# A change to a kernel

A Trainium2 kernel in Tile for eight cores. Each change is traced through the code before it is run; then its result is given, and at the end why.

## The inputs

From the reference program:

~~~python
kernel_name = 'mk_seq_preln_d2_jaxref_r8_e9e58f'
~~~

The reference program's inputs, by name, type and shape, before any split over the cores:

~~~text
L0_attn_x: bfloat16 [16, 256, 128]
L0_attn_Wq: bfloat16 [128, 128]
L0_attn_bq: bfloat16 [128]
L0_attn_Wk: bfloat16 [128, 128]
L0_attn_bk: bfloat16 [128]
L0_attn_Wv: bfloat16 [128, 128]
L0_attn_bv: bfloat16 [128]
L0_attn_Wg: bfloat16 [128, 128]
L0_attn_bg: bfloat16 [128]
L0_attn_Wo: bfloat16 [128, 128]
L0_attn_bo: bfloat16 [128]
L0_attn_gamma: bfloat16 [128]
L0_attn_beta: bfloat16 [128]
L0_ffn_gate_w: bfloat16 [128, 64]
L0_ffn_gate_b: bfloat16 [64]
L0_ffn_w1: bfloat16 [64, 128, 512]
L0_ffn_b1: bfloat16 [64, 512]
L0_ffn_w2: bfloat16 [64, 512, 128]
L0_ffn_b2: bfloat16 [64, 128]
L1_attn_W_kv_down: bfloat16 [128, 128]
L1_attn_W_k_up: bfloat16 [128, 128]
L1_attn_W_v_up: bfloat16 [128, 128]
L1_attn_W_q: bfloat16 [128, 128]
L1_attn_W_q_rope: bfloat16 [128, 32]
L1_attn_W_k_rope: bfloat16 [128, 32]
L1_attn_W_o: bfloat16 [128, 128]
L1_ffn_Wr: bfloat16 [8, 128]
L1_ffn_W1: bfloat16 [8, 512, 128]
L1_ffn_W2: bfloat16 [8, 128, 256]
~~~

## The kernel

This version passes the check below. Parts that the changes do not touch are left out, as marked.

~~~python
import numpy as np
import ml_dtypes
import concourse.tile as tile
import concourse.bass as bass
from concourse import mybir
BF = mybir.dt.bfloat16
H = mybir.dt.float16
I32 = mybir.dt.int32
F = mybir.dt.float32
U32 = mybir.dt.uint32
ACT = mybir.ActivationFunctionType
ALU = mybir.AluOpType
# ... lines 13 to 26 left out
def _tables():
# ... lines 28 to 33 left out
    parts["M1"] = np.where(p[None, :] > p[:, None], -1e30, 0.0)
    parts["M2"] = np.where(p[:, None] > p[None, :], -1e30, 0.0)
# ... lines 36 to 38 left out
    for h in SMALL:
        if h == 0:
            gm.append((s == t).astype(np.float64))
        else:
            gm.append(((s // (2 * h) == t // (2 * h)) & (s % (2 * h) < h) & (t % (2 * h) >= h)).astype(np.float64))
# ... lines 44 to 54 left out
    parts["iota"] = np.broadcast_to(np.arange(64.0), (128, 64))
# ... lines 56 to 63 left out
    for k, v in parts.items():
        order[k] = (off, v.shape[1])
        off += v.shape[1]
        arrs.append(v)
# ... lines 68 to 70 left out
    fp["base"] = np.broadcast_to(512.0 * (eg // 8) + 256.0 * (eg % 2) + (eg % 8) // 2 - 3.0, (128, 64))
    r = p % 64
    hm = np.zeros((128, 4))
    for hh in range(4):
        hm[:, hh] = np.where(r < 32, (r // 8 == hh), 1.0)
    fp["hm"] = hm
# ... lines 77 to 87 left out
    for k, v in fp.items():
        forder[k] = (off, v.shape[1])
        off += v.shape[1]
        farrs.append(v)
    ft = np.concatenate(farrs, axis=1).astype(np.float32)
    sel = (np.arange(8)[None, :] < np.arange(8)[:, None]).astype(np.float32)
    hb = np.repeat(hm[:, :, None], 256, axis=2).reshape(128, 1024).astype(np.float16)
    hneg = -hb
    return bt, order, ft, forder, sel, hb, hneg
def kernel(tc, ins, outs):
    nc = tc.nc
    V, S, G, T, D = nc.vector, nc.scalar, nc.gpsimd, nc.tensor, nc.sync
# ... lines 100 to 105 left out
    with tc.sbuf_pool(name="sb", bufs=1) as sb, \
         tc.sbuf_pool(name="wk", bufs=2) as wk, \
         tc.psum_pool(name="pa", bufs=8) as pa, \
         tc.tile_pool(name="dr", bufs=1, space=bass.MemoryType.DRAM) as dr:
        def b1(name, dt=F, n=512):
            return pa.tile([128, n], dt, name=name, tag="b1")
        def mm(out, lhsT, rhs, start=True, stop=True, **kw):
            return T.matmul(out, lhsT=lhsT, rhs=rhs, start=start, stop=stop, skip_group_check=True, **kw)
# ... lines 114 to 124 left out
        def load_col(k, eng=D):
            t = sb.tile([128, 1], BF, name="c_" + k)
            eng.dma_start(out=t[:], in_=ins[k][:].unsqueeze(1))
            return t
        def load_row(k, eng=D):
            n = ins[k].shape[-1]
            t = sb.tile([1, n], BF, name="r_" + k)
            eng.dma_start(out=t[:], in_=ins[k][:].unsqueeze(0))
# ... lines 133 to 174 left out
        Wo1 = load_w("L1_attn_W_o")
# ... lines 176 to 183 left out
        HB = sb.tile([128, 4, 256], H, name="HB")
        D.dma_start(out=HB[:].rearrange("p h k -> p (h k)"), in_=hb_d[:, :])
        KMG = [sb.tile([128, 2, 2, 4, 256], H, name=f"KMG{b}") for b in range(2)]
        for b in range(2):
            for i in range(2):
                for xy in range(2):
                    o_ = slice(64 - 64 * i, 128 - 64 * i)
                    D.dma_start(out=KMG[b][o_, i, xy].rearrange("p h k -> p (h k)"), in_=hn_d[o_, :])
# ... lines 192 to 196 left out
        def warm(func, src):
            S.activation(wsink[:], src, func)
        warm(ACT.Sigmoid, mhalf[0:1, 0:1])
        identH = sb.tile([128, 128], H, name="identH")
        identF = sb.tile([128, 128], F, name="identF")
        def stats(src, name, tiles=(0, 1, 2, 3), off=0):
            nt = len(tiles)
            st = wk.tile([128, nt, 6], F, name=name + "_st", tag=f"st{nt}")
            mv = sb.tile([128, nt, 2], F, name=name + "_mv")
            rs = sb.tile([128, nt], F, name=name + "_rs")
            for j, c in enumerate(tiles):
                V.bn_stats(out=st[:, j, :], in_=src[:, c, :])
            for j in range(nt):
                V.bn_aggr(out=mv[:, j, :], in_=st[:, j, :])
            V.tensor_scalar(out=rs[:], in0=mv[:, :, 1], scalar1=1e-5, scalar2=None, op0=ALU.add)
            G.tensor_tensor(out=rs[:], in0=rs[:], in1=mhalf[:, 0:nt], op=ALU.pow)
            return mv, rs
        def norm1(dst, src, mv, rs, j):
            V.tensor_scalar(out=dst, in0=src, scalar1=mv[:, j, 0:1], scalar2=rs[:, j:j + 1], op0=ALU.subtract, op1=ALU.mult)
        def transpose2(dst, src2, name, eng=None):
            p = pa.tile([128, 256], H, name=name + "_p", tag="b1")
            for c in range(2):
                T.transpose(p[:, c * 128:(c + 1) * 128], src2[:, c, :], identH[:])
            (eng or S.copy)(dst, p[:])
        QKL_ = sb.tile([128, 5120], H, name="QKL", tag="big")
        QKL = QKL_[:].rearrange("p (l z t) -> p l z t", l=5, z=2)
        for li in range(3):
            G.memset(QKL[:, li], 0.0)
# ... lines 225 to 229 left out
        mv0, rs0 = stats(xs, "ln0")
        V.tensor_copy(identH[:], ident)
# ... lines 232 to 242 left out
        G.tensor_tensor(out=xnbo[:], in0=xn[:], in1=bo[:].unsqueeze(1).broadcast_to([128, 4, 128]), op=ALU.add)
# ... lines 244 to 253 left out
        V.tensor_scalar(out=QK[:, 1, :], in0=pk[:], scalar1=bk[:], scalar2=None, op0=ALU.add)
        pv = b1("pv")
        mm(pv[:], ones[0:1, :], bv[:].unsqueeze(1).broadcast_to([1, 4, 128]), True, False)
# ... lines 257 to 259 left out
        def halves(ap, h):
            return ap.rearrange("p (n two h) -> p n two h", two=2, h=h)
        psm = [b1(f"psm{z}", n=384) for z in range(2)]
        msk = [sb.tile([128, 3, 128], H, name=f"msk{z}") for z in range(2)]
        def small(h):
            li = SMALL.index(h)
            pv_ = psm[li // 3][:].rearrange("p (l c t) -> p l c t", l=3, c=4)
            for b in range(16):
                i, c = b % 4, b // 4
                sl = slice(32 * b, 32 * b + 32)
                kk = QK[:, 1, sl] if h <= 1 else QKL[:, li - 1, 1, sl]
                qq = QK[:, 0, sl] if h == 0 else QKL[:, li - 1, 0, sl]
                mm(pv_[32 * i:32 * i + 32, li % 3, c, :], kk, qq, tile_position=(0, 32 * i))
        def mask3(z):
            gm = C("gm").rearrange("p (z l t) -> p z l t", z=2, l=3)[:, z].unsqueeze(2).broadcast_to([128, 3, 4, 32])
            V.tensor_tensor(out=msk[z][:].rearrange("p l (c t) -> p l c t", c=4),
                            in0=psm[z][:].rearrange("p (l c t) -> p l c t", l=3, c=4), in1=gm, op=ALU.mult)
# ... lines 277 to 279 left out
        for h in [1, 2, 4, 8, 16, 32, 64, 128]:
# ... lines 281 to 291 left out
            if h < 128:
                nx = RS2 if h == 1 else wk.tile([128, 2, 512], F, name=f"RS{2 * h}", tag="RS", bufs=3)
                nR, nS = halves(nx[:, 0, :], h), halves(nx[:, 1, :], h)
                V.tensor_tensor(out=nR[:, :, 1, :], in0=R_[:, :, 1, :], in1=R_[:, :, 0, h - 1:h].broadcast_to([128, nb, h]), op=ALU.mult)
                S.copy(nR[:, :, 0, :], R_[:, :, 0, :])
                if h == 1:
                    S.copy(nS[:, :, 0, :], R_[:, :, 1, :])
                else:
                    V.tensor_tensor(out=nS[:, :, 0, :], in0=S_[:, :, 0, :], in1=R_[:, :, 1, h - 1:h].broadcast_to([128, nb, h]), op=ALU.mult)
                    S.copy(nS[:, :, 1, :], S_[:, :, 1, :])
            if h > 1:
                G.tensor_tensor(out=halves(Kd, h)[:, :, 0, :], in0=k_[:, :, 0, :], in1=S_[:, :, 0, :], op=ALU.mult)
            qe = G if h in (4, 16, 64) else V
            qe.tensor_tensor(out=halves(Qd, h)[:, :, 1, :], in0=q_[:, :, 1, :], in1=R_[:, :, 1, :], op=ALU.mult)
            if h == 1:
                S.copy(vsb[:].rearrange("p c d -> p (c d)"), pv[:])
            if h <= 16:
                small(h)
            if h == 4:
                mask3(0)
                ba = sb.tile([128, 128], H, name="ba")
                V.tensor_tensor(out=ba[:], in0=msk[0][:, 0, :], in1=msk[0][:, 1, :], op=ALU.add)
                V.tensor_tensor(out=ba[:], in0=ba[:], in1=msk[0][:, 2, :], op=ALU.add)
# ... lines 315 to 318 left out
        V.tensor_tensor(out=bb[:], in0=msk[1][:, 0, :], in1=msk[1][:, 1, :], op=ALU.add)
        V.tensor_tensor(out=ba[:], in0=ba[:], in1=msk[1][:, 2, :], op=ALU.add)
        bav, bbv = (t[:].rearrange("p (c t) -> p c t", c=4) for t in (ba, bb))
        for i in range(4):
            r_ = slice(32 * i, 32 * i + 32)
            V.tensor_tensor(out=ATd[r_, :, r_], in0=bav[r_], in1=bbv[r_], op=ALU.add)
# ... lines 325 to 333 left out
        S.mul(ATd[0:32, :, 32:64], pbv[0:32, :, 32:64], 0.125)
        S.mul(ATd[64:96, :, 96:128], pbv[64:96, :, 96:128], 0.125)
        S.mul(ATd[0:64, :, 64:128], pbv[0:64, :, 64:128], 0.125)
# ... lines 337 to 340 left out
        S.mul(ATx[:].rearrange("p a b -> p (a b)"), px[:, 0:256], 0.125)
# ... lines 342 to 345 left out
        for a in range(2):
            po = b1(f"po{a}", n=256)
            for c in (2 * a, 2 * a + 1):
                cs = slice((c % 2) * 128, (c % 2) * 128 + 128)
# ... lines 350 to 352 left out
            hs = slice(256 * a, 256 * a + 256)
            S.mul(oT[:, hs], po[:], 0.125)
# ... lines 355 to 357 left out
            V.scalar_tensor_tensor(out=y[:, 2 * a:2 * a + 2].rearrange("p c d -> p (c d)"), in0=py[:], scalar=64.0,
                                   in1=xnbo[:, 2 * a:2 * a + 2].rearrange("p c d -> p (c d)"), op0=ALU.mult, op1=ALU.add)
        ln1 = []
        for a in range(2):
            tl = (2 * a, 2 * a + 1)
            mv, rs = stats(y, f"ln1{a}", tl)
            ln1.append(rs)
            for j, c in enumerate(tl):
                V.scalar_tensor_tensor(out=yt[:, c, :], in0=y[:, c, :], scalar=mv[:, j, 0:1], in1=gam[:], op0=ALU.subtract, op1=ALU.mult)
# ... lines 367 to 372 left out
        G.tensor_tensor(out=xpb[:], in0=xs[:], in1=bet[:].unsqueeze(1).broadcast_to([128, 4, 128]), op=ALU.add)
        plgs = []
        for a in range(2):
            plg = b1(f"plg{a}", n=128)
            mm(plg[:], ones[0:1, :], gb[:].unsqueeze(1).broadcast_to([1, 2, 64]), True, False)
            plgs.append(plg)
        for a in range(2):
            tl = (2 * a, 2 * a + 1)
            for j, c in enumerate(tl):
                V.scalar_tensor_tensor(out=x1[:, c, :], in0=yt[:, c, :], scalar=ln1[a][:, j:j + 1], in1=xpb[:, c, :], op0=ALU.mult, op1=ALU.add)
            mv, rs = stats(x1, f"ln2{a}", tl)
            for j, c in enumerate(tl):
                norm1(x2b[:, c, :], x1[:, c, :], mv, rs, j)
            transpose2(x2T[:, 256 * a:256 * a + 256], x2b[:, 2 * a:2 * a + 2, :], f"x2T{a}")
            plg = plgs[a]
            for j, c in enumerate(tl):
                mm(plg[:, j * 64:(j + 1) * 64], x2T[:, c * 128:(c + 1) * 128], gw[:], False, j == 1)
            for j, c in enumerate(tl):
                V.max(out=mx[:, c, :], in_=plg[:, j * 64:(j + 1) * 64])
            V.tensor_tensor(out=Mk[:, :, 2 * a:2 * a + 2, :].rearrange("p s c e -> p c s e"), in0=plg[:].rearrange("p (c s e) -> p c s e", c=2, e=8),
                            in1=mx[:, 2 * a:2 * a + 2, 2:3].unsqueeze(2).broadcast_to([128, 2, 8, 8]), op=ALU.is_ge)
            S.copy(lg[:, 2 * a:2 * a + 2, :].rearrange("p c e -> p (c e)"), plg[:])
# ... lines 395 to 401 left out
        pt = pa.tile([128, 512], BF, name="pt", tag="b1")
        T.transpose(pt[:, 0:128], Wd[:], ident)
        T.transpose(pt[:, 128:136], Wr[:], ident[0:8, 0:8])
        WdT = sb.tile([128, 136], BF, name="WdT")
        S.copy(WdT[:], pt[:, 0:136])
# ... lines 407 to 411 left out
        S.copy(WKV[:], pc[:, 0:288])
        ptw = pa.tile([128, 1024], BF, name="ptw", tag="b1")
        for c in range(4):
            T.transpose(ptw[:, c * 128:(c + 1) * 128], w1f[:, c, :], ident)
        for c in range(2):
            T.transpose(ptw[:, 512 + c * 128:512 + (c + 1) * 128], w2f[:, c * 128:(c + 1) * 128], ident)
        WTm = sb.tile([128, 768], BF, name="WTm")
        S.copy(WTm[:], ptw[:, 0:768])
        WE = sb.tile([128, 8, 768], BF, name="WE")
# ... lines 421 to 423 left out
        with tc.collective(replica_groups=GROUPS, shared_outs=[xall[:], Mall[:], call[:], WE[:]], sems=4) as cc:
# ... lines 425 to 429 left out
            i3 = cc.remote_dma_broadcast_einops(WE[:], WTm[:], remote_sem=s3, repeat="R p f -> S p R f")
# ... lines 431 to 433 left out
            cc.wait_inc(s3, i3, acquire=[WE[:]])
# ... lines 435 to 437 left out
        for z in range(2):
# ... lines 439 to 443 left out
            S.copy(Wb[:, 4 * z:4 * z + 4], pwv[0:32])
# ... lines 445 to 448 left out
        V.tensor_tensor(out=SE[:, 1, :], in0=pp[0:32, :], in1=tot[:], op=ALU.add)
        Pb = sb.tile([32, 8], BF, name="Pb")
        V.tensor_scalar(out=Pb[:], in0=SE[:, 0, :], scalar1=100.0, scalar2=None, op0=ALU.min)
        AB = sb.tile([32, 2, 8, 64], BF, name="AB", tag="s2d")
        iota32 = C("iota", 32).unsqueeze(1).broadcast_to([32, 8, 64])
        for z in range(2):
            V.tensor_tensor(out=AB[:, z], in0=iota32, in1=SE[:, z].unsqueeze(2).broadcast_to([32, 8, 64]), op=ALU.is_ge)
        och = sb.tile([32, 8, 64], BF, name="och")
        V.tensor_tensor(out=och[:], in0=AB[:, 0], in1=AB[:, 1], op=ALU.subtract)
        pG = b1("pG")
        for e in range(8):
            mm(pG[:, 64 * e:64 * e + 64], Wb[:, e, :], och[:, e, :], True, False)
            mm(pG[:, 64 * e:64 * e + 64], Pb[:, e:e + 1].broadcast_to([32, 128]), och[:, e, :], False, True)
        Lt = sb.tile([128, 8, 64], BF, name="Lt")
        V.tensor_tensor(out=Lt[:], in0=pG[:].rearrange("p (e s) -> p e s", e=8),
                        in1=C("iota").unsqueeze(1).broadcast_to([128, 8, 64]), op=ALU.is_le)
# ... lines 465 to 475 left out
        V.tensor_scalar(out=tix[:], in0=pr[:], scalar1=4095.0, scalar2=None, op0=ALU.min)
        xg = sb.tile([128, 4, 128], H, name="xg")
        xrows = xall[:].rearrange("r p c d -> (r p c) d")
        for j in range(4):
            G.indirect_dma_start(out=xg[:, j, :], out_offset=None, in_=xrows,
# ... lines 481 to 485 left out
        mm(pcu[:], selh[:].broadcast_to([8, 128]), call[:].unsqueeze(1).broadcast_to([8, 4, 64]), True, False)
# ... lines 487 to 493 left out
        V.tensor_tensor(out=dl[:], in0=mx3[:, 0:3], in1=mx3[:, 0:1].broadcast_to([128, 3, 4]), op=ALU.subtract)
# ... lines 495 to 500 left out
        for q in range(4):
            ph = b1(f"ph{q}")
            mm(ph[:], eb1[:], ident[0:32, 8 * q:8 * q + 8].unsqueeze(2).broadcast_to([32, 8, 64]), True, False)
            phs.append(ph)
        def second(j):
            js = slice(128 * j, 128 * j + 128)
# ... lines 507 to 512 left out
            V.tensor_copy(ysb[:, js], pyy[:])
        with tc.manual_schedule(engines={mybir.EngineType.PE}):
            for j in range(4):
                js = slice(128 * j, 128 * j + 128)
                pxj = pa.tile([128, 128], H, name="pxj", tag="b1")
                T.transpose(pxj[:], xg[:, j, :], identH[:])
                V.tensor_copy(xbT[:, js], pxj[:])
                if j >= 2:
                    second(j - 2)
                for jj in range(8):
                    e, hc = 2 * j + jj // 4, jj % 4
                    mm(phs[j][:, 64 * jj:64 * jj + 64], ew1[:, e, hc * 128:(hc + 1) * 128], xbT[:, 64 * e:64 * e + 64], False, jj == 7)
                S.activation(hT[:, 8 * j:8 * j + 8, :].rearrange("p a b -> p (a b)"), phs[j][:], ACT.Gelu)
            second(2)
            second(3)
        yall = dr.tile([8, 128, 4, 128], H, name="yall")
        yv = yall[:].rearrange("r p c d -> p r (c d)")
        with tc.collective(replica_groups=GROUPS, shared_outs=[yall[:]], sems=1) as cc:
            (s0,) = cc.sems
            inc = 0
            for z in range(2):
                zs = slice(256 * z, 256 * z + 256)
                inc += cc.remote_dma_broadcast_einops(yv[:, :, zs], ysb[:, zs], remote_sem=s0, repeat="R p f -> S p R f")
            cc.wait_inc(s0, inc, acquire=[yall[:]])
        warm(ACT.Exp, ysb[0:1, 511:512])
        vld = sb.tile([128, 4, 64], F, name="vld")
        V.tensor_scalar(out=vld[:].rearrange("p c e -> p (c e)"), in0=pcu[:], scalar1=64.5, scalar2=None, op0=ALU.is_le)
        slot = sb.tile([128, 4, 64], F, name="slot")
        V.tensor_scalar(out=slot[:].rearrange("p c e -> p (c e)"), in0=pcu[:], scalar1=4.0, scalar2=None, op0=ALU.mult)
        V.tensor_tensor(out=slot[:], in0=slot[:], in1=CF("base").unsqueeze(1).broadcast_to([128, 4, 64]), op=ALU.add)
        V.tensor_tensor(out=slot[:], in0=slot[:], in1=vld[:], op=ALU.mult)
        oh = sb.tile([128, 3, 4, 64], F, name="oh")
        for k in range(3):
            V.tensor_tensor(out=oh[:, k], in0=lg[:], in1=mx[:, :, k:k + 1].broadcast_to([128, 4, 64]), op=ALU.is_equal)
            V.tensor_tensor(out=oh[:, k], in0=oh[:, k], in1=slot[:], op=ALU.mult)
        rix = sb.tile([128, 3, 4], F, name="rix")
        V.tensor_reduce(out=rix[:], in_=oh[:], op=ALU.add, axis=AX.X)
        gv = sb.tile([128, 3, 4], F, name="gv")
        V.tensor_scalar(out=gv[:], in0=rix[:], scalar1=0.5, scalar2=None, op0=ALU.is_ge)
        rixu = sb.tile([128, 3, 4], U32, name="rixu")
        V.tensor_scalar(out=rixu[:], in0=rix[:], scalar1=-1.0, scalar2=0.0, op0=ALU.add, op1=ALU.max)
        om = sb.tile([128, 3, 4], F, name="om")
        V.tensor_scalar(out=om[:], in0=sg[:], scalar1=-1.0, scalar2=1.0, op0=ALU.mult, op1=ALU.add)
        V.reciprocal(out=om[:], in_=om[:])
        V.tensor_tensor(out=sg[:], in0=sg[:], in1=om[:], op=ALU.mult)
        sm = sb.tile([128, 4], F, name="sm")
        V.tensor_reduce(out=sm[:], in_=sg[:].rearrange("p k c -> p c k"), op=ALU.add, axis=AX.X)
        V.reciprocal(out=sm[:], in_=sm[:])
        V.tensor_tensor(out=gv[:], in0=gv[:], in1=sg[:], op=ALU.mult)
        V.tensor_tensor(out=gv[:], in0=gv[:], in1=sm[:].unsqueeze(1).broadcast_to([128, 3, 4]), op=ALU.mult)
        WP = sb.tile([128, 6, 128], H, name="WP")
        V.memset(WP[:, 4:6, :], 0.0)
        def wp(lo, hi):
            return WP[:, lo:hi, :].rearrange("p x (i s) -> p x i s", i=2)
        for lo, wm, wr in ((0, Wq1[:], Wqr[:]), (2, WKV[:, 0:128], WKV[:, 256:288])):
            S.copy(wp(lo, lo + 2)[:, :, :, 0:32], wm.rearrange("p (x i s) -> p x i s", x=2, i=2))
            S.copy(wp(lo, lo + 2)[:, :, :, 32:64], wr.unsqueeze(1).unsqueeze(1).broadcast_to([128, 2, 2, 32]))
            z = 4 + lo // 2
            S.copy(wp(z, z + 1)[:, 0, :, 48:64], wr[:, 0:16].unsqueeze(1).broadcast_to([128, 2, 16]))
            S.mul(wp(z, z + 1)[:, 0, :, 32:48], wr[:, 16:32].unsqueeze(1).broadcast_to([128, 2, 16]), -1.0)
        V.tensor_copy(identF[:], ident)
        yrows = yall[:].rearrange("r p c d -> (r p c) d")
        x2 = sb.tile([128, 4, 128], F, name="x2", tag="s2a")
        ygs = {}
        def fetch(c):
            ygs[c] = sb.tile([128, 3, 128], H, name=f"yg{c}")
            for k in range(3):
                G.indirect_dma_start(out=ygs[c][:, k, :], out_offset=None, in_=yrows,
                                     in_offset=bass.IndirectOffsetOnAxis(ap=rixu[:, k, c:c + 1], axis=0))
        def combine(c):
            for k in range(3):
                V.scalar_tensor_tensor(out=x2[:, c, :], in0=ygs[c][:, k, :], scalar=gv[:, k, c:c + 1],
                                       in1=(x1 if k == 0 else x2)[:, c, :], op0=ALU.mult, op1=ALU.add)
        NB = 2
        SC = float(1.0 / np.sqrt(40.0))
        x3 = sb.tile([128, 4, 128], F, name="x3", tag="s2b")
        okm = sb.tile([128, 2, 2, 16], BF, name="okm")
        QG = [sb.tile([128, 2, 2, 256], H, name=f"QG{b}") for b in range(NB)]
        KX = [sb.tile([128, 2, 256], H, name=f"KX{b}") for b in range(NB)]
        va = [sb.tile([128, 2, 16, 9], H, name=f"va{b}") for b in range(NB)]
# ... lines 593 to 666 stand in the diff
        def scores(b, items):
            for kt, xy, i in items:
                nq = 2 - kt
                n = 4 // nq
                w = wtile(kt, xy, i)
                for z in range(nq):
                    ps_ = b1("st")
                    o = ps_[:].rearrange("p (h q) -> p h q", h=n)
                    mm(o[:, :, 0:128], ident, C("M2").unsqueeze(1).broadcast_to([128, n, 128]), True, False)
                    for g in range(n):
                        mm(o[:, g, :], KMG[b][:, i, xy, n * z + g, kt * 128:kt * 128 + 128], QG[b][:, i, xy, kt * 128:256], False, True)
                    S.activation(w[:, n * z:n * z + n, :], o, ACT.Exp, scale=SC)
                WT[b][kt, xy, i] = w
        def attend_max(b):
            NEG = wk.tile([128, 2, 128], BF, name="NEG", tag="NEG")
            NMT = wk.tile([128, 2, 128], BF, name="NMT", tag="NMT")
            V.memset(NEG[:], 0.0)
            for qt in range(2):
                for xy, i in GRP:
                    rows = slice(64 * i, 64 * i + 64)
                    co = 64 * i + 4 * xy
                    for kt in range(qt + 1):
                        ps_ = b1("sc")
                        o = ps_[:].rearrange("p (h k) -> p h k", h=4)
                        diag = kt == qt
                        mm(o, QG[b][rows, i, xy, qt * 128:qt * 128 + 128], KMG[b][rows, i, xy, :, kt * 128:kt * 128 + 128], True, not diag,
                           tile_position=(64 * i, 0))
                        if diag:
                            mm(o, ident, C("M1").unsqueeze(1).broadcast_to([128, 4, 128]), False, True)
                        n4 = wk.tile([128, 4], F, name=f"n4{kt}", tag=f"n4{kt}")
                        V.tensor_reduce(out=n4[:], in_=o, op=ALU.max, axis=AX.X, negate=True)
                        if kt == 0:
                            first = n4
                    if qt == 0:
                        V.tensor_copy(NEG[:, qt, co:co + 4], n4[:])
                    else:
                        V.tensor_tensor(out=NEG[:, qt, co:co + 4], in0=n4[:], in1=first[:], op=ALU.min)
                pn = pa.tile([128, 128], BF, name="pn", tag="b1")
                T.transpose(pn[:], NEG[:, qt, :], ident)
                V.tensor_copy(NMT[:, qt, :], pn[:])
            Wt = {}
            for kt in range(2):
                for xy, i in GRP:
                    rows = slice(64 * i, 64 * i + 64)
                    tp = (64 * i, 0)
                    nq = 2 - kt
                    w = wtile(kt, xy, i)
                    for qi in range(nq):
                        qt = kt + qi
                        ps_ = b1("st")
                        o = ps_[:].rearrange("p (h q) -> p h q", h=4)
                        diag = qt == kt
                        if diag:
                            mm(o, ident, C("M2").unsqueeze(1).broadcast_to([128, 4, 128]), True, False)
                        for hh in range(4):
                            col = 64 * i + 4 * xy + hh
                            mm(o[:, hh, :], KMG[b][rows, i, xy, hh, kt * 128:kt * 128 + 128], QG[b][rows, i, xy, qt * 128:qt * 128 + 128],
                               (not diag) and hh == 0, False, tile_position=tp)
# ... lines 725 to 735 stand in the diff
            xt = sb.tile([128, 256], H, name=f"x4T{b}{tag}")
            transpose2(xt[:], xh, f"x4T{b}{tag}")
# ... lines 738 to 743 stand in the diff
            for j in range(2):
# ... lines 745 to 758 stand in the diff
            for j in range(2):
# ... lines 760 to 810 stand in the diff
            okf = sb.tile([1, 1], F, name=f"okf{b}")
            V.tensor_reduce(out=okf[:], in_=pok[0:1, :], op=ALU.add, axis=AX.X)
            oki = sb.tile([1, 1], I32, name=f"oki{b}")
            V.tensor_copy(oki[:], okf[:])
            return oki
        def fallback(b, oki):
# ... lines 817 to 823 stand in the diff
            oall = ob[:, 2048 * b:2048 * b + 2048].rearrange("p (r f) -> p r f", r=8)
            with tc.collective(replica_groups=GROUPS, shared_outs=[oall], sems=1) as cc:
                (s0,) = cc.sems
# ... lines 827 to 857 stand in the diff
~~~

## The check

Each version is built for the chip and then run in the instruction-level simulator with its race detector on. The run must end, and the outputs must be finite and agree with the reference within bounds. A version can fail by a data race, a semaphore race, a deadlock, NaN or inf, wrong values, a read of memory that it has not written, or a refusal by the build. The simulator fills memory that was never written with NaN and refuses most reads of bytes that still belong to an earlier tile. Tile gives a tile its slot at its first write; tiles of one tag take their slots in the order in which the code first writes them, while other ready work may be reordered; a deadlock over slots is found when the kernel is built.

## Change 1, to the kernel above

~~~diff
--- before.py
+++ after.py
@@ -593,74 +593,86 @@
         for b in range(NB):
             V.memset(va[b][:, :, :, 8:9], 1.0)
         hm = CF("hm")
-        def project(b):
-            tl = (2 * b, 2 * b + 1)
-            mv, rs = stats(x2, f"ln3{b}", tl)
+        lnx = {}
+        def proj_stats(b):
+            lnx[b] = stats(x2, f"ln3{b}", (2 * b, 2 * b + 1))
+        prj = {}
+        def proj_pe(b):
+            mv, rs = lnx[b]
             xh = sb.tile([128, 2, 128], H, name=f"x3h{b}")
             for j in range(2):
                 norm1(xh[:, j, :], x2[:, 2 * b + j, :], mv, rs, j)
             xt = sb.tile([128, 256], H, name=f"x3T{b}")
             transpose2(xt[:], xh, f"x3T{b}")
-            p1 = [b1("p1k"), b1("p1q")]
-            for w in (2, 3, 0, 1):
-                mm(p1[0 if w >= 2 else 1][:, (w % 2) * 256:(w % 2 + 1) * 256], WP[:, w, :], xt[:])
-            p2 = b1("p2")
+            pk_, p2, pq_ = b1("p1k"), b1("p2"), b1("p1q")
+            for w in range(2):
+                mm(pk_[:, w * 256:(w + 1) * 256], WP[:, 2 + w, :], xt[:])
             for w in range(2):
                 mm(p2[:, w * 256:(w + 1) * 256], WP[:, 4 + w, :], xt[:])
+            for w in range(2):
+                mm(pq_[:, w * 256:(w + 1) * 256], WP[:, w, :], xt[:])
             pv1 = b1("pv1", n=256)
             for qt in range(2):
                 mm(pv1[:, qt * 128:(qt + 1) * 128], xt[:, qt * 128:(qt + 1) * 128], WKV[:, 128:256])
+            S.copy(va[b][:, :, :, 0:8], pv1[:].rearrange("p (c h d) -> p c h d", c=2, d=8))
+            prj[b] = (pk_, p2, pq_)
+        def proj_rot(b):
+            pk_, p2, pq_ = prj[b]
             t1 = sb.tile([128, 4, 256], H, name=f"t1{b}")
             r2 = sb.tile([128, 2, 256], H, name=f"r2{b}")
             cosb = CF("cos").unsqueeze(1).broadcast_to([128, 2, 256])
-            V.tensor_tensor(out=t1[:, 2:4], in0=p1[0][:].rearrange("p (w t) -> p w t", w=2), in1=cosb, op=ALU.mult)
+            V.tensor_tensor(out=t1[:, 2:4], in0=pk_[:].rearrange("p (w t) -> p w t", w=2), in1=cosb, op=ALU.mult)
             V.tensor_tensor(out=r2[:], in0=p2[:].rearrange("p (w t) -> p w t", w=2),
                             in1=CF("sin").unsqueeze(1).broadcast_to([128, 2, 256]), op=ALU.mult)
             V.tensor_tensor(out=KX[b][:], in0=t1[:, 2:4], in1=r2[:, 1:2].broadcast_to([128, 2, 256]), op=ALU.add)
-            V.tensor_tensor(out=t1[:, 0:2], in0=p1[1][:].rearrange("p (w t) -> p w t", w=2), in1=cosb, op=ALU.mult)
+            hi = slice(64, 128)
             if b == 0:
                 for hh in range(4):
-                    S.mul(KMG[b][64:128, 1, :, hh, :], KX[b][64:128], hm[64:128, hh:hh + 1])
+                    S.mul(KMG[b][hi, 1, :, hh, :], KX[b][hi], hm[hi, hh:hh + 1])
             else:
-                for xy in range(2):
-                    G.tensor_tensor(out=KMG[b][64:128, 1, xy], in0=KX[b][64:128, xy].unsqueeze(1).broadcast_to([64, 4, 256]), in1=HB[64:128], op=ALU.mult)
-            for i in range(2):
-                rw = slice(64 * i, 64 * i + 64)
-                V.tensor_tensor(out=QG[b][rw, i], in0=t1[rw, 0:2], in1=r2[rw, 0:1].broadcast_to([64, 2, 256]), op=ALU.add)
-            for xy in range(2):
-                V.tensor_tensor(out=KMG[b][0:64, 0, xy], in0=KX[b][0:64, xy].unsqueeze(1).broadcast_to([64, 4, 256]), in1=HB[0:64], op=ALU.mult)
-            for i in range(2):
+                G.tensor_tensor(out=KMG[b][hi, 1, 0], in0=KX[b][hi, 0].unsqueeze(1).broadcast_to([64, 4, 256]), in1=HB[hi], op=ALU.mult)
+                for hh in range(4):
+                    S.mul(KMG[b][hi, 1, 1, hh, :], KX[b][hi, 1], hm[hi, hh:hh + 1])
+            V.tensor_tensor(out=t1[:, 0:2], in0=pq_[:].rearrange("p (w t) -> p w t", w=2), in1=cosb, op=ALU.mult)
+            def qrow(i):
                 rw = slice(64 * i, 64 * i + 64)
                 ot = slice(64 - 64 * i, 128 - 64 * i)
+                V.tensor_tensor(out=QG[b][rw, i], in0=t1[rw, 0:2], in1=r2[rw, 0:1].broadcast_to([64, 2, 256]), op=ALU.add)
                 V.tensor_tensor(out=QG[b][ot, i], in0=QG[b][rw, i], in1=KX[b][rw], op=ALU.mult)
-            S.copy(va[b][:, :, :, 0:8], pv1[:].rearrange("p (c h d) -> p c h d", c=2, d=8))
+            def kmask(xy):
+                V.tensor_tensor(out=KMG[b][0:64, 0, xy], in0=KX[b][0:64, xy].unsqueeze(1).broadcast_to([64, 4, 256]), in1=HB[0:64], op=ALU.mult)
+            qrow(0)
+            kmask(0)
+            kmask(1)
+            qrow(1)
         GRP = [(xy, i) for i in range(2) for xy in range(2)]
-        def mix(b, Wt, check):
-            for qt in range(2):
-                c = 2 * b + qt
-                pav = b1("pav", n=144)
-                pv_ = pav[:].rearrange("p (h d) -> p h d", d=9)
-                for xy, i in GRP:
-                    for hh in range(4):
-                        h = 8 * xy + 4 * i + hh
-                        for kt in range(qt + 1):
-                            qo = (qt - kt) * 128
-                            mm(pv_[:, h, :], Wt[kt, xy, i][:, hh, qo:qo + 128], va[b][:, kt, h, :], kt == 0, kt == qt)
-                rc = wk.tile([128, 16], F, name="rc", tag="rc")
-                V.reciprocal(out=rc[:], in_=pv_[:, :, 8])
-                at = wk.tile([128, 16, 8], H, name="at", tag="at")
-                V.tensor_tensor(out=at[:], in0=pv_[:, :, 0:8], in1=rc[:].unsqueeze(2).broadcast_to([128, 16, 8]), op=ALU.mult)
-                if check:
-                    ok1 = wk.tile([128, 16], F, name="ok1", tag="ok1")
-                    V.tensor_scalar(out=ok1[:], in0=rc[:], scalar1=1e30, scalar2=None, op0=ALU.is_le)
-                    V.scalar_tensor_tensor(out=okm[:, b, qt], in0=pv_[:, :, 8], scalar=1e30, in1=ok1[:], op0=ALU.is_le, op1=ALU.mult)
-                pat = pa.tile([128, 128], H, name="pat", tag="b1")
-                T.transpose(pat[:], at[:].rearrange("p h d -> p (h d)"), identH[:])
-                atT = wk.tile([128, 128], H, name="atT", tag="atT")
-                S.copy(atT[:], pat[:])
-                pz = b1("pz", n=128)
-                mm(pz[:], atT[:], Wo1[:])
-                V.tensor_tensor(out=x3[:, c, :], in0=pz[:], in1=x2[:, c, :], op=ALU.add)
+        def mix_av(b, qt, Wt, check):
+            pav = b1("pav", n=144)
+            pv_ = pav[:].rearrange("p (h d) -> p h d", d=9)
+            for xy, i in GRP:
+                for hh in range(4):
+                    h = 8 * xy + 4 * i + hh
+                    for kt in range(qt + 1):
+                        qo = (qt - kt) * 128
+                        mm(pv_[:, h, :], Wt[kt, xy, i][:, hh, qo:qo + 128], va[b][:, kt, h, :], kt == 0, kt == qt)
+            rc = wk.tile([128, 16], F, name="rc", tag="rc")
+            V.reciprocal(out=rc[:], in_=pv_[:, :, 8])
+            at = wk.tile([128, 16, 8], H, name="at", tag="at")
+            V.tensor_tensor(out=at[:], in0=pv_[:, :, 0:8], in1=rc[:].unsqueeze(2).broadcast_to([128, 16, 8]), op=ALU.mult)
+            if check:
+                ok1 = wk.tile([128, 16], F, name="ok1", tag="ok1")
+                V.tensor_scalar(out=ok1[:], in0=rc[:], scalar1=1e30, scalar2=None, op0=ALU.is_le)
+                V.scalar_tensor_tensor(out=okm[:, b, qt], in0=pv_[:, :, 8], scalar=1e30, in1=ok1[:], op0=ALU.is_le, op1=ALU.mult)
+            return at
+        def mix_out(b, qt, at):
+            c = 2 * b + qt
+            pat = pa.tile([128, 128], H, name="pat", tag="b1")
+            T.transpose(pat[:], at[:].rearrange("p h d -> p (h d)"), identH[:])
+            atT = wk.tile([128, 128], H, name="atT", tag="atT")
+            S.copy(atT[:], pat[:])
+            pz = b1("pz", n=128)
+            mm(pz[:], atT[:], Wo1[:])
+            V.tensor_tensor(out=x3[:, c, :], in0=pz[:], in1=x2[:, c, :], op=ALU.add)
         def wtile(kt, xy, i):
             return wk.tile([128, 4, (2 - kt) * 128], BF, name=f"w{kt}{xy}{i}", tag=f"w{kt}{xy}{i}")
         WT = [{}, {}]
@@ -725,11 +737,13 @@
                             mm(o[:, hh, :], ident[rows, col:col + 1].broadcast_to([64, 128]), NMT[rows, qt, :], False, hh == 3, tile_position=tp)
                         S.activation(w[:, :, qi * 128:qi * 128 + 128], o, ACT.Exp, scale=SC)
                     Wt[kt, xy, i] = w
-            mix(b, Wt, False)
+            for qt in range(2):
+                mix_out(b, qt, mix_av(b, qt, Wt, False))
         xo = sb.tile([128, 4, 128], BF, name="xo")
-        def ffn_head(b, tag, tanh):
-            tl = (2 * b, 2 * b + 1)
-            mv, rs = stats(x3, f"ln4{b}{tag}", tl)
+        def ffn_norm(b, tag):
+            return stats(x3, f"ln4{b}{tag}", (2 * b, 2 * b + 1))
+        def ffn_in(b, tag, ms):
+            mv, rs = ms
             xh = sb.tile([128, 2, 128], H, name=f"x4h{b}{tag}")
             for j in range(2):
                 norm1(xh[:, j, :], x3[:, 2 * b + j, :], mv, rs, j)
@@ -738,6 +752,8 @@
             pl = b1("pl", n=16)
             for j in range(2):
                 mm(pl[:, j * 8:(j + 1) * 8], xt[:, j * 128:(j + 1) * 128], WdT[:, 128:136])
+            return xt, pl
+        def ffn_route(xt, pl):
             l4 = wk.tile([128, 2, 8], F, name="l4", tag="l4")
             V.tensor_copy(l4[:].rearrange("p c e -> p (c e)"), pl[:])
             m4 = wk.tile([128, 2, 8], F, name="m4", tag="m4")
@@ -745,14 +761,14 @@
                 V.max(out=m4[:, j, :], in_=l4[:, j, :])
             mid = wk.tile([128, 2, 1], F, name="mid", tag="mid")
             V.tensor_tensor(out=mid[:], in0=m4[:, :, 0:1], in1=m4[:, :, 1:2], op=ALU.add)
+            k4 = wk.tile([128, 2, 8], F, name="k4", tag="k4")
+            V.tensor_tensor(out=k4[:], in0=l4[:], in1=m4[:, :, 1:2].broadcast_to([128, 2, 8]), op=ALU.is_ge)
             d4 = wk.tile([128, 2, 8], F, name="d4", tag="d4")
             for j in range(2):
                 V.scalar_tensor_tensor(out=d4[:, j, :], in0=mid[:, j, :].broadcast_to([128, 8]), scalar=-0.5, in1=l4[:, j, :], op0=ALU.mult, op1=ALU.add)
             e4 = wk.tile([128, 2, 8], F, name="e4", tag="e4")
             S.activation(e4[:], d4[:], ACT.Tanh)
-            k4 = wk.tile([128, 2, 8], F, name="k4", tag="k4")
-            V.tensor_tensor(out=k4[:], in0=l4[:], in1=m4[:, :, 1:2].broadcast_to([128, 2, 8]), op=ALU.is_ge)
-            V.tensor_scalar(out=k4[:], in0=k4[:], scalar1=0.25 if tanh else 0.5, scalar2=None, op0=ALU.mult)
+            V.tensor_scalar(out=k4[:], in0=k4[:], scalar1=0.5, scalar2=None, op0=ALU.mult)
             g4 = wk.tile([128, 2, 8], H, name="g4", tag="g4")
             V.scalar_tensor_tensor(out=g4[:], in0=e4[:], scalar=1.0, in1=k4[:], op0=ALU.add, op1=ALU.mult)
             pg4 = pa.tile([128, 256], H, name="pg4", tag="b1")
@@ -760,51 +776,57 @@
                 T.transpose(pg4[0:8, j * 128:(j + 1) * 128], g4[:, j, :], identH[:])
             gT = wk.tile([8, 256], H, name="gT", tag="gT")
             V.tensor_copy(gT[:], pg4[0:8, :])
-            xws = []
-            for e2 in range(4):
-                pw4 = b1("pw4")
-                xw = wk.tile([128, 2, 256], H, name="xw", tag=f"xw{e2}", bufs=2)
-                for z in range(2):
-                    e = 2 * e2 + z
-                    mm(pw4[:, 256 * z:256 * z + 256], identH[0:8, e:e + 1].broadcast_to([8, 128]), gT[:])
-                xb2 = xt[:].unsqueeze(1).broadcast_to([128, 2, 256])
-                if e2 < 2:
-                    V.tensor_tensor(out=xw[:], in0=xb2, in1=pw4[:].rearrange("p (z t) -> p z t", z=2), op=ALU.mult)
-                else:
-                    gB = wk.tile([128, 2, 256], H, name="gB", tag="gB")
-                    S.copy(gB[:].rearrange("p z t -> p (z t)"), pw4[:])
-                    G.tensor_tensor(out=xw[:], in0=xb2, in1=gB[:], op=ALU.mult)
-                xws.append(xw)
-            return xt, xws, tanh
-        def ffn_body(b, xt, xws, tanh):
+            return gT
+        def ffn_gate(xt, gT, e2):
+            pw4 = b1("pw4")
+            xw = wk.tile([128, 2, 256], H, name="xw", tag=f"xw{e2}", bufs=2)
+            for z in range(2):
+                e = 2 * e2 + z
+                mm(pw4[:, 256 * z:256 * z + 256], identH[0:8, e:e + 1].broadcast_to([8, 128]), gT[:])
+            V.tensor_tensor(out=xw[:], in0=xt[:].unsqueeze(1).broadcast_to([128, 2, 256]), in1=pw4[:].rearrange("p (z t) -> p z t", z=2), op=ALU.mult)
+            return xw
+        def ffn_acc(b):
             po4 = b1("po4", n=256)
             mm(po4[:], C("zero", 1), ones[0:1, :].unsqueeze(1).broadcast_to([1, 2, 128]), True, False)
             for j in range(2):
                 sel = identF[:].rearrange("p (m two) -> p two m", two=2)[:, j, :]
                 for t in range(2):
                     mm(po4[64 * t:64 * t + 64, j * 128:(j + 1) * 128], sel, x3[:, 2 * b + t, :], False, False, tile_position=(0, 64 * t))
+            return po4
+        def ffn_up(e, xt, xws, tanh):
+            pgt = b1("pgt")
+            pvl = b1("pvl")
+            for f in range(2):
+                mm(pgt[:, f * 256:(f + 1) * 256], WE[:, e, 256 + f * 128:256 + (f + 1) * 128], xt[:])
+            for f in range(2):
+                mm(pvl[:, f * 256:(f + 1) * 256], WE[:, e, f * 128:(f + 1) * 128], xws[e // 2][:, e % 2, :])
+            sl = wk.tile([128, 512], H, name="sl", tag="sl")
+            ac = wk.tile([128, 2, 256], H, name=f"ac{e}", tag=f"ac{e % 2}")
+            acf = ac[:].rearrange("p f t -> p (f t)")
+            if tanh:
+                th = wk.tile([128, 512], H, name="th", tag="th")
+                S.activation(th[:], pgt[:], ACT.Tanh, scale=0.5)
+                V.scalar_tensor_tensor(out=sl[:], in0=th[:], scalar=1.0, in1=pgt[:], op0=ALU.add, op1=ALU.mult)
+                V.scalar_tensor_tensor(out=acf, in0=sl[:], scalar=0.5, in1=pvl[:], op0=ALU.mult, op1=ALU.mult)
+            else:
+                S.activation(sl[:], pgt[:], ACT.Silu)
+                V.tensor_tensor(out=acf, in0=pvl[:], in1=sl[:], op=ALU.mult)
+            return ac
+        def ffn_down(e, ac, po4):
+            acv = ac[:].rearrange("p f (m two) -> p f two m", two=2)
+            for j in range(2):
+                for f in range(2):
+                    mm(po4[:, j * 128:(j + 1) * 128], acv[:, f, j, :], WE[:, e, 512 + f * 128:512 + (f + 1) * 128], False, e == 7 and f == 1)
+        def ffn_end(b, po4):
+            S.copy(xo[:, 2 * b:2 * b + 2, :].rearrange("p c d -> p (c d)"), po4[:])
+        def ffn_all(b, tag):
+            xt, pl = ffn_in(b, tag, ffn_norm(b, tag))
+            gT = ffn_route(xt, pl)
+            xws = [ffn_gate(xt, gT, e2) for e2 in range(4)]
+            po4 = ffn_acc(b)
             for e in range(8):
-                pgt = b1("pgt")
-                pvl = b1("pvl")
-                for f in range(2):
-                    mm(pgt[:, f * 256:(f + 1) * 256], WE[:, e, 256 + f * 128:256 + (f + 1) * 128], xt[:])
-                for f in range(2):
-                    mm(pvl[:, f * 256:(f + 1) * 256], WE[:, e, f * 128:(f + 1) * 128], xws[e // 2][:, e % 2, :])
-                sl = wk.tile([128, 512], H, name="sl", tag="sl")
-                if tanh:
-                    th = wk.tile([128, 512], H, name="th", tag="th")
-                    S.activation(th[:], pgt[:], ACT.Tanh, scale=0.5)
-                    V.scalar_tensor_tensor(out=sl[:], in0=th[:], scalar=1.0, in1=pgt[:], op0=ALU.add, op1=ALU.mult)
-                else:
-                    S.activation(sl[:], pgt[:], ACT.Silu)
-                ac = wk.tile([128, 2, 256], H, name=f"ac{e}", tag=f"ac{e % 2}")
-                V.tensor_tensor(out=ac[:].rearrange("p f t -> p (f t)"), in0=pvl[:], in1=sl[:], op=ALU.mult)
-                acv = ac[:].rearrange("p f (m two) -> p f two m", two=2)
-                for j in range(2):
-                    for f in range(2):
-                        mm(po4[:, j * 128:(j + 1) * 128], acv[:, f, j, :], WE[:, e, 512 + f * 128:512 + (f + 1) * 128],
-                           False, e == 7 and f == 1)
-            S.copy(xo[:, 2 * b:2 * b + 2, :].rearrange("p c d -> p (c d)"), po4[:])
+                ffn_down(e, ffn_up(e, xt, xws, True), po4)
+            ffn_end(b, po4)
         def flag(b):
             pok = b1("pok", n=32)
             mm(pok[0:1, :], ones[:, 0:1], okm[:, b].rearrange("p q h -> p (q h)"))
@@ -817,7 +839,7 @@
             rv = nc.values_load(oki[0:1, 0:1], min_val=0, max_val=4096)
             with tc.If(rv < 4096):
                 attend_max(b)
-                ffn_body(b, *ffn_head(b, "m", b == 0))
+                ffn_all(b, "m")
         out2 = outs[0][:, :, :].flatten_outer_dims().rearrange("(r b p c) d -> b p r (c d)", r=8, b=2, c=2)
         ob = sb.tile([128, 5120], BF, name="oall", tag="big")
         def emit(b):
@@ -827,31 +849,83 @@
                 i0 = cc.remote_dma_broadcast_einops(oall, xo[:, 2 * b:2 * b + 2, :].rearrange("p c d -> p (c d)"), remote_sem=s0, repeat="R p f -> S p R f")
                 cc.wait_inc(s0, i0, acquire=[oall])
             D.dma_start(out=out2[b], in_=oall)
-        ALLG = [(kt, xy, i) for kt in range(2) for xy, i in GRP]
-        with tc.manual_schedule(engines={mybir.EngineType.PE, mybir.EngineType.Pool}):
+        I0 = [(0, 0, 0), (0, 1, 0)]
+        I1 = [(0, 0, 1), (0, 1, 1)]
+        K1 = [(1, xy, i) for xy, i in GRP]
+        ET = mybir.EngineType
+        with tc.manual_schedule(engines={ET.PE, ET.Pool, ET.DVE, ET.Activation}):
             fetch(0)
             fetch(1)
             combine(0)
             combine(1)
             fetch(2)
-            project(0)
+            proj_stats(0)
             fetch(3)
+            proj_pe(0)
             combine(2)
+            proj_rot(0)
+            scores(0, I0)
             combine(3)
-            scores(0, ALLG[:2])
-            project(1)
-        scores(0, ALLG[2:])
-        mix(0, WT[0], True)
-        f0 = flag(0)
-        scores(1, ALLG)
-        h0 = ffn_head(0, "", True)
-        mix(1, WT[1], True)
-        f1 = flag(1)
-        ffn_body(0, *h0)
-        h1 = ffn_head(1, "", False)
-        warm(ACT.Silu, WT[1][ALLG[-1]][0:1, 3, 127:128])
-        fallback(0, f0)
-        emit(0)
-        ffn_body(1, *h1)
-        fallback(1, f1)
-        emit(1)
+            proj_stats(1)
+            proj_pe(1)
+            scores(0, I1)
+            proj_rot(1)
+            scores(0, K1)
+            a00 = mix_av(0, 0, WT[0], True)
+            a01 = mix_av(0, 1, WT[0], True)
+            mix_out(0, 0, a00)
+            scores(1, I0[:1])
+            mix_out(0, 1, a01)
+            f0 = flag(0)
+            m0 = ffn_norm(0, "")
+            scores(1, I0[1:])
+            scores(1, I1[:1])
+            xt0, pl0 = ffn_in(0, "", m0)
+            scores(1, I1[1:])
+            g0 = ffn_route(xt0, pl0)
+            scores(1, K1[:2])
+            xw0 = [ffn_gate(xt0, g0, e2) for e2 in range(2)]
+            scores(1, K1[2:])
+            po0 = ffn_acc(0)
+            up = {}
+            up[0] = ffn_up(0, xt0, xw0, True)
+            xw0 += [ffn_gate(xt0, g0, e2) for e2 in range(2, 4)]
+            a10 = mix_av(1, 0, WT[1], True)
+            a11 = mix_av(1, 1, WT[1], True)
+            up[1] = ffn_up(1, xt0, xw0, False)
+            mix_out(1, 0, a10)
+            ffn_down(0, up[0], po0)
+            mix_out(1, 1, a11)
+            up[2] = ffn_up(2, xt0, xw0, False)
+            ffn_down(1, up[1], po0)
+            f1 = flag(1)
+            m1 = ffn_norm(1, "")
+            up[3] = ffn_up(3, xt0, xw0, False)
+            ffn_down(2, up[2], po0)
+            xt1, pl1 = ffn_in(1, "", m1)
+            up[4] = ffn_up(4, xt0, xw0, False)
+            ffn_down(3, up[3], po0)
+            g1 = ffn_route(xt1, pl1)
+            up[5] = ffn_up(5, xt0, xw0, False)
+            ffn_down(4, up[4], po0)
+            xw1 = [ffn_gate(xt1, g1, e2) for e2 in range(2)]
+            up[6] = ffn_up(6, xt0, xw0, False)
+            ffn_down(5, up[5], po0)
+            xw1 += [ffn_gate(xt1, g1, e2) for e2 in range(2, 4)]
+            up[7] = ffn_up(7, xt0, xw0, False)
+            ffn_down(6, up[6], po0)
+            po1 = ffn_acc(1)
+            ffn_down(7, up[7], po0)
+            ffn_end(0, po0)
+            fallback(0, f0)
+            emit(0)
+            prev = None
+            for e in range(8):
+                ac = ffn_up(e, xt1, xw1, False)
+                if prev is not None:
+                    ffn_down(e - 1, prev, po1)
+                prev = ac
+            ffn_down(7, prev, po1)
+            ffn_end(1, po1)
+            fallback(1, f1)
+            emit(1)
~~~

### Trace

1. Hunks in order.
 - Projection: `project` splits into `proj_stats`, `proj_pe`, `proj_rot`. PSUM tiles of tag b1 are x3T{b}_p in transpose2, then p1k, p2, p1q, pv1. SBUF buffers t1, r2, KX, KMG and QG keep their shapes. For b=1 half of KMG rows 64:128 moves from Pool to ScalarE.
 - Mixing: `mix` splits into `mix_av` and `mix_out`; tag at now carries a tile between the two.
 - `attend_max` calls both in turn.
 - FFN head: splits into `ffn_norm`, `ffn_in`, `ffn_route`, `ffn_gate`. The k4 factor is 0.5 always, and gB with its Pool multiply goes.
 - FFN body: splits into `ffn_acc`, `ffn_up`, `ffn_down`, `ffn_end`, with the tanh form rescaled in acf.
 - Schedule: everything, including `fallback` and `emit`, enters one manual_schedule over PE, Pool, DVE and Activation. The Silu warm goes.

2. Projection, arithmetic. Old p1[0] held WP 2 and 3 (keys), p1[1] held WP 0 and 1. New `mm(pk_[:, w * 256:(w + 1) * 256], WP[:, 2 + w, :], xt[:])` puts WP 2 at columns 0:256 and WP 3 at 256:512, the same layout. pq_ takes WP 0 and 1. Each is 512 fp32, one bank. t1[:, 2:4] reads pk_, r2 reads p2, t1[:, 0:2] reads pq_: same values as before.

3. Do the KMG rows keep their mask? For b=1, xy=0 is written by Pool with HB[hi]; xy=1 by `S.mul(KMG[b][hi, 1, 1, hh, :], KX[b][hi, 1], hm[hi, hh:hh + 1])` for hh 0 to 3. HB comes from hb, which is hm repeated 256 times, so the values agree. All 4 heads of both xy are covered. Pool reads KX and HB in SBUF only, so the rule that GpSimd never touches PSUM is kept.

4. `qrow(i)`: the first add writes QG[rw, i], the second reads QG[rw, i] and KX[rw] and writes the other half. Both SBUF inputs start in the same quadrant (0 for i=0, 64 for i=1). The output half differs, which is not the two-input condition for a Vector hang. i=0 fills rows 0:64 then 64:128; i=1 the reverse. Rows 64-64i of KMG come from the earlier load of hn_d. Every operand of `scores(0, I0)` is therefore written above it, in `proj_rot(0)` or by a load; I1 uses qrow(1) and the S.mul rows, also above.

5. Reads of x2. `proj_stats(0)` follows combine(0) and combine(1); `proj_stats(1)` follows combine(2) and combine(3). `lnx[1]` is set before `proj_pe(1)`, and `prj[1]` before `proj_rot(1)`. Pool order is fetch 0, 1, 2, the pow of ln3 b=0, fetch 3, the pow of b=1, then the KMG multiply. None of those needs a later Pool instruction.

6. PSUM slots, 8 in tag b1. Can a tile wait for one that frees only later in the program? First trip: x3T0_p frees at its copy, pv1 at the va copy, leaving 3 held; proj_rot(0) frees them before scores. `proj_pe(1)` leaves pk_, p2, pq_ held across `scores(0, I1)`, which writes 4 st tiles, each freed by its Exp. Live by program order is 4 at that point; with all four engines in program order, ScalarE reaches those Exps without needing `proj_rot(1)`.

7. Middle: pl0 is held across `scores(1, I1[1:])`, whose two st tiles free in turn. po0 is held from ffn_acc(0) to `ffn_end(0, po0)`. With it come pgt and pvl, a pw4, pav or pz: about 4 live. Last: po1 is created before ffn_down(7), so po0 and po1 overlap, and po1 stays through fallback(0). Inside the If attend_max needs two sc or st tiles, and ffn_all needs its po4 plus pgt and pvl: at most 4 more. No point reaches 8. Since each release lies above the write that needs it, serial program order is a valid execution.

8. Tags in wk with 2 slots. at: a00 and a01 are both live, released by mix_out(0,0) and mix_out(0,1), above a10. ac0 and ac1: up[2] takes the second ac0 slot, up[4] needs up[0] released, and `ffn_down(0, up[0], po0)` stands above. xw0 to xw3: xw0 and xw1 sets fill two slots; fallback(0) needs a third tile, and the b=0 set is last read in up[7], above it. fallback(1) comes after every read of xw1. w tags: WT[0] is read out by mix_av(0,1), WT[1] by mix_av(1,1), both above the fallbacks.

9. Are weights ready for each mixing call? `mix_av(0, 1, ...)` needs kt 0 and 1 over GRP: I0, I1, K1 have run. For b=1, I0[:1], I0[1:], I1[:1], I1[1:], K1[:2], K1[2:] make 8 items, all before a10. No key is missing.

10. Accumulation into po0 across other matmuls. po0 has its own bank; `mm(po4[:], C("zero", 1), ... True, False)` covers all 128 partitions and 256 columns, and every later write passes start False. A start elsewhere clears only its own bank, as the Trainium skill's PSUM page states. In pav each head's start, then its kt=1 matmul, precede the next head's start, so a cleared bit costs nothing.

11. Tanh form. Silu(x) is 0.5·x·(1+tanh(x/2)). sl is (th+1)·pgt, and acf is `scalar=0.5` times sl times pvl. Old code put that half in k4 as 0.25. New k4 uses 0.5 for both forms, so mixing tanh for e=0 with Silu for e=1 to 7 is consistent. Each vector instruction has one PSUM tensor (pgt, then pvl). th is written before it is read. The fallback's `True` for b=1 is consistent too.

12. Gates 2 and 3: V reads xt in SBUF and pw4 in PSUM, one PSUM input; gB leaves no reader. up[1] reads xw0[0]; up[4] reads xw0[2], appended earlier by `xw0 +=`. k4 is compared before d4 and scaled after e4, with the same operands.

13. x3 and xo overlap. fallback(0) rewrites x3 tiles 0 and 1 and xo 0:2; ffn_acc(0) and ffn_end(0) stand above, ffn_acc(1) reads tiles 2 and 3 only. `emit(0)` sends xo 0:2 after fallback(0); ffn_end(1) writes 2:4. okm for each b is written by both mix_av calls before its flag.

14. Is the If or the collective disturbed by the manual block? Both emits come in the same order on all cores, and Pool has no instruction after emit(0) that a peer's emit(0) needs first. How the builder treats an If inside a manual schedule is not in the code; no printed line shows a refusal.

15. Space: sb tiles keep names and shapes, gB goes, and no tag gains a slot.

16. Weighing: no fault was found. The riskiest new access is po1, open across fallback(0) beside po0; step 7's count and the separate bank close it. The forecast is a pass, with the If and collectives inside the manual block as the remaining doubt.

Verdict before the run: it passes the check (chance of passing: 77 in 100).

### Result

The version deadlocked.

~~~text
concourse.bass_interp.DeadlockException: Deadlock detected!
Tile sc_1572 (needed by I-1568, BassTileConditionalBlock from kernel.py::840) is waiting for a slot of tag 'b1' of pool 'pa' (bufs=8); only 1 of that tag's slots is held (by po4_1543), but this control-flow block can't start until as many are free as its body uses.
If the tiles on a line above must be live at the same time, raise bufs= for their tag or give some of them another tag.
Core 0, ins I-2047, InstRemoteDMABroadcastHostgenTriggerAnt from kernel.py::847 deadlocked waiting for instruction I-1568, BassTileConditionalBlock from kernel.py::840 to start in instruction I-2047
Core 0, ins I-2048, InstRegisterAlu from kernel.py::847 deadlocked waiting for instruction I-2047, InstRemoteDMABroadcastHostgenTriggerAnt from kernel.py::847 to start in instruction I-2048
Core 0, ins I-2049, InstRemoteDMABroadcastHostgenTriggerAnt from kernel.py::849 deadlocked waiting for instruction I-2047, InstRemoteDMABroadcastHostgenTriggerAnt from kernel.py::847 to complete in instruction I-2049
Core 0, ins I-2049, InstRemoteDMABroadcastHostgenTriggerAnt from kernel.py::849 deadlocked waiting for instruction I-2046, InstTensorCopy from kernel.py::821 to complete in instruction I-2049
Core 0, ins I-2049, InstRemoteDMABroadcastHostgenTriggerAnt from kernel.py::849 deadlocked waiting for instruction I-2048, InstRegisterAlu from kernel.py::847 to start in instruction I-2049
Core 0, ins I-2050, InstRemoteWaitInc from kernel.py::850 deadlocked waiting for instruction I-2049, InstRemoteDMABroadcastHostgenTriggerAnt from kernel.py::849 to complete in instruction I-2050
Core 0, ins I-2050, InstRemoteWaitInc from kernel.py::850 deadlocked waiting for instruction I-2047, InstRemoteDMABroadcastHostgenTriggerAnt from kernel.py::847 to start in instruction I-2050
Core 0, ins I-2051, InstDMACopy from kernel.py::851 deadlocked waiting for instruction I-2050, InstRemoteWaitInc from kernel.py::850 to complete in instruction I-2051
[cut]
~~~

## Trying a fix

The message says that the conditional block I-1568 cannot start: its body, at tile `sc_1572`, needs tag `b1` slots, and `po4_1543` holds one of the 8. `ffn_end(0, po0)` has released `po0`, so that holder is `po1`, set off by `po1 = ffn_acc(1)` above `fallback(0, f0)`. The body of `attend_max` and `ffn_all` writes far more than 8 `b1` tiles, and the block claims its slots before it starts, so all 8 must be free. Step 7's peak of 4 live tiles is the wrong measure. `po1` is released by `ffn_end(1, po1)`, below the block, so each waits for the other. The sends I-2047 and I-2049 only queue behind; the list is cut. With the body's tiles left as they are, a repair must leave no `b1` tile open over an If. Opening `po1` after `emit(0)` does so and keeps the interleaving; `fallback(1, f1)` already follows `ffn_end(1, po1)`.

~~~diff
--- before.py
+++ after.py
@@ -915,9 +915,9 @@
             up[7] = ffn_up(7, xt0, xw0, False)
             ffn_down(6, up[6], po0)
-            po1 = ffn_acc(1)
             ffn_down(7, up[7], po0)
             ffn_end(0, po0)
             fallback(0, f0)
             emit(0)
+            po1 = ffn_acc(1)
             prev = None
             for e in range(8):
~~~

With `po1` first written after `emit(0)`, no `b1` tile crosses either If, so 8 of 8 can be free. Its operands, `x3` tiles 2 and 3, are finished by then and untouched by `fallback(0)`. The `xw` tags keep one of two slots held over the If, and its body needs only one more of each. The remaining risk is a race or slot fault in the large manual schedule that the deadlock hid; none was found in the printed lines. Chance of passing: 86 in 100.

The patched version passed the check.

The run confirms that moving `po1 = ffn_acc(1)` below `emit(0)` removes the deadlock and that it hid no second fault the check sees; the patched version was not run on a chip. The patch cures the fault for the check. It gives up only opening `po1` before `ffn_down(7, up[7], po0)`, so its first matmuls no longer stand ahead of the block. Between `fallback(0, f0)` and `emit(0)` is another place by the same rule, though it was not run.

## Why change 1 failed

The rule comes from the message: a control-flow block "can't start until as many are free as its body uses". Inside the block slots are reused, yet the demand is taken up front as a whole.

Before the change, `ffn_body(1, *h1)` created its accumulator itself, below `fallback(0, f0)` and `emit(0)`, and released it before `fallback(1, f1)`. No b1 tile was carried over either If.

On a chip. The build stops while the instructions are being ordered, so no program exists and nothing reaches a chip.

The trace in hindsight. Step 7 found the exact place: "po1 stays through fallback(0)". It then counted the body as "at most 4 more" and closed with "No point reaches 8". It assumed that the block draws slots one by one as ordinary code does, although Tile schedules everything inside an `If` as one discrete unit. The diff offered the comparison: before the change po4 is opened in `ffn_body`, which the old schedule calls for b=1 only after `fallback(0, f0)`, while the added lines open po1 above that call and close it below.

Step 7's sentence "serial program order is a valid execution" fails for the same reason. Step 14 asked about the order of the emits and about a refusal, not about slots. Step 16 named the right access and closed it with the wrong count. The patched version moves that one line and leaves the rest of the schedule as the trace read it.

To carry over. When a reordering leaves a pool tile open across a control-flow block, such as a Tile `If`, whose body uses the same tag, compare the free slots at the block's entry with all the slots its body uses, not with the peak live inside it.
